# A change to a kernel

A Trainium2 kernel in raw Bass. Each change is traced through the code before it is run; then its result is given, and at the end why.

## The inputs

From the reference program:

~~~python
kernel_name = 'mk_decoder_postln_d2_seqx_r8_ce7ea5'
~~~

The reference program's inputs, by name, type and shape:

~~~text
x: float32 [4, 256, 256]
ctx_512: float32 [4, 256, 64]
L0_attn_Wqkv: float32 [768, 256]
L0_attn_bqkv: float32 [768]
L0_attn_Wout: float32 [256, 256]
L0_attn_bout: float32 [256]
L0_xattn_W_k: float32 [64, 64]
L0_xattn_b_k: float32 [64]
L0_xattn_ln_gamma: float32 [256]
L0_xattn_ln_beta: float32 [256]
L0_ffn_W_g: float32 [1024, 256]
L0_ffn_W_u: float32 [1024, 256]
L0_ffn_W_d: float32 [256, 1024]
L1_attn_wq: float32 [256, 2048]
L1_attn_bq: float32 [2048]
L1_attn_wkv: float32 [256, 1024]
L1_attn_bkv: float32 [1024]
L1_attn_wo: float32 [2048, 256]
L1_xattn_Wq: float32 [256, 256]
L1_xattn_Wkv_expand: float32 [512, 64]
L1_xattn_Wout: float32 [256, 256]
L1_ffn_gate_w: float32 [16, 256]
L1_ffn_expert_bias: float32 [16]
L1_ffn_w_gate: float32 [16, 128, 256]
L1_ffn_w_up: float32 [16, 128, 256]
L1_ffn_w_down: float32 [16, 256, 128]
L1_ffn_sw_gate: float32 [128, 256]
L1_ffn_sw_up: float32 [128, 256]
L1_ffn_sw_down: float32 [256, 128]
~~~

## The kernel

This version passes the check below. Parts that the changes do not touch are left out, as marked.

~~~python
from contextlib import ExitStack
import numpy as np
import concourse.bass as bass
from concourse import mybir
F32 = mybir.dt.float32
F32R = mybir.dt.float32r
BF16 = mybir.dt.bfloat16
U32 = mybir.dt.uint32
ACT = mybir.ActivationFunctionType
ALU = mybir.AluOpType
AX = mybir.AxisListType
P = 128
B, S, D = 4, 256, 256
TILES = B * S // P
C = D // P
NH, HD = 16, 16
# ... lines 17 to 19 left out
E, I, TOPK = 16, 128, 4
# ... lines 21 to 25 left out
UN = 12
UW = 12
N_P, N_PT = 4, 3
N_E = 4
T_LAG = 13
SH = T_LAG + 2
KQ, KT = 3 * HD, 3 * HD + 1
class Steps:
    def __init__(self, sem):
        self.sem = sem
# ... lines 36 to 50 left out
def build(nc, t, stop=6):
    ctx = ExitStack()
    with ctx:
        def sb(name, shape, dt=F32):
            return ctx.enter_context(nc.sbuf_tensor(name, shape, dt))
        def sem(name):
            return ctx.enter_context(nc.semaphore(name))
        X = sb("X", [P, TILES, D])
# ... lines 59 to 64 left out
        mv = sb("mv", [P, B, 2, 2])
        veps = sb("veps", [P, B, 2])
        rstd = sb("rstd", [P, B, 2])
        mhalf = sb("mhalf", [P, 8])
        wqkv = sb("wqkv", [P, C, 3 * D])
        wout = sb("wout", [P, C, D])
        bqk = sb("bqk", [P, 4])
        bqs = sb("bqs", [P, 2])
        bv = sb("bv", [P, D])
        bout = sb("bout", [P, D])
# ... lines 75 to 81 stand in the diff
        pbuf = sb("pbuf", [P, 2 * N_E, 512])
        prob, probT, pexp = pbuf[:, 0:N_P, :], pbuf[:, N_P:N_P + N_PT, :], pbuf[:, :, :].rearrange("p (n e) k -> p n e k", e=2)
        nmx = sb("nmx", [P, 2, 2, 4, 2])
        mT = sb("mT", [NH, 2, P], F32R)
        ones = sb("ones", [NH, P], F32R)
        ou = sb("ou", [P, 512])
        orv = sb("orv", [P, 16])
        aq = sb("aq", [P, 2, D])
        nmax = sb("nmax", [P, N_P, 4])
        rsum = sb("rsum", [P, N_P, 4])
# ... lines 92 to 132 left out
        top = sb("top", [P, TILES, 8])
        topi = sb("topi", [P, TILES, 8], U32)
        topf = sb("topf", [P, TILES, 8])
        iota = sb("iota", [P, E])
        csum = sb("csum", [P, TILES])
        cinv = sb("cinv", [P, TILES])
        cw = sb("cw", [P, TILES, E + 1])
        cwe = sb("cwe", [P, 2, TILES])
        with ExitStack() as early:
            def sb_early(name, shape, dt=F32):
                return early.enter_context(nc.sbuf_tensor(name, shape, dt))
# ... lines 144 to 148 left out
            vw = sb_early("vw", [P, TILES, DW])
            aw = sb_early("aw", [P, 2, QPG, S], F32R)
        XTr = sb("XTr", [P, 2, C, B * S], F32R)
        hid = sb("hid", [P, 4, 2, 512], F32R)
        wr = sb("wr", [P, 2, 2, 3 * D], F32R)
        sc_ = sb("sc_", [P, TILES, E])
        sel = sb("sel", [P, TILES, E])
        eq = sb("eq", [P, TILES, TOPK, E])
        pick = sb("pick", [P, TILES, E])
        cws = sb("cws", [P, TILES, E])
        stk_flat = stk[:, :, :, :, :].rearrange("p r a h s -> p (r a h s)")
        wo_parts_ = stk_flat[:, 0:2 * QPG * D].rearrange("p (a n) -> p a n", a=2)
# ... lines 161 to 167 stand in the diff
        def bank(name):
            return ctx.enter_context(nc.psum_tensor(name, [P, 512], F32))
        pSS, pTT = (ctx.enter_context(nc.psum_tensor(name, [P, 2, 512], F32)) for name in ("pS", "pTO"))
        pS = [pSS[:, 0, :], pSS[:, 1, :]]
# ... lines 172 to 178 stand in the diff
        vn_zeroed = sem("values_zeroed")
# ... lines 180 to 186 stand in the diff
        passed = {e: sem("passed_" + e) for e in ("dve", "pe", "pool", "sp")}
        score = Steps(sem("score_done"))
        maxed = Steps(sem("max_done"))
        exped = Steps(sem("exp_done"))
        recip = Steps(sem("recip_done"))
        normed = Steps(sem("norm_done"))
        transp = Steps(sem("transpose_done"))
        copied = Steps(sem("probT_done"))
        pved = Steps(sem("pv_done"))
        oread = Steps(sem("out_read"))
# ... lines 197 to 268 left out
        def stack(which, e, rows, b, pr, cols):
            return stk[64 * e:64 * e + rows, slot(b), 0 if which == "q" else 1, pr, cols]
# ... lines 271 to 276 left out
        def slot_uses(sub, b):
            return BATCHES_AT[sub] // 2 + b // 2
        def half_at(sub, b, half):
            return 2 * (BATCHES_AT[sub] + b) + half
        def by_head(ap, kind):
            return ap.rearrange("p (h k) -> p h k", h=4 if kind == "first" else 2)
        FIRST_STEP = -13
        WIDE_AT = 67 + SH
        WIDE_FROM = 83 + SH
        WIDE_READY = 89 + SH
        STEPS_END = {0: WIDE_FROM + 34 if stop > 3 else WIDE_READY, 4: (B - 1) * UN + 23 + SH}
        FRONT_STEPS = 24
# ... lines 289 to 294 stand in the diff
            return None
        def f_unit(o, at):
            return (o - at) // 2 if 0 <= o - at < 8 and (o - at) % 2 == 0 else None
        PASSES = [(0, 0), (1, 0), (0, 1)]
        W_PIECES = ([(ww[:, c * 512 + m * 256:c * 512 + m * 256 + 256], wq_parts[:, :, c, m * 256:m * 256 + 256])
                     for c in range(C) for m in range(2)]
                    + [(ww[:, 1024:1536].rearrange("p (c n) -> p c n", c=C)[:, :, 0:P], wk_parts)])
        WO_PIECES = [(ww[:, 1536 + D * h:1536 + D * (h + 1)], wo_parts_[:, :, D * h:D * (h + 1)]) for h in range(QPG)]
        SECOND_AT = {"first": WIDE_READY - WIDE_FROM, "middle": 0, "last": 0}
        DELAY = {"first": SECOND_AT["first"] - 1, "middle": 0, "last": 0}
# ... lines 305 to 341 left out
        block = ctx.enter_context(nc.Block())
        @block.tensor
        def _(pe):
# ... lines 345 to 365 left out
            def max_scores(sub, b, j):
                half, kind = S_KINDS[j]
                if j % 3 == 0:
                    pe.wait_ge(stacked[slot(b)][half], 64 * (slot_uses(sub, b) + 1))
# ... lines 370 to 383 left out
            def turned_scores(sub, b, j):
                half, kind = T_KINDS[j]
                if j % 3 == 0:
                    pe.wait_ge(m_land[slot(b)][half], 32 * (slot_uses(sub, b) + 1))
# ... lines 388 to 453 left out
            def project(sub, b, what):
# ... lines 455 to 458 left out
                if sub == 4 and b == 0:
                    pe.wait_ge(ld["x2"], 48)
                if sub == 0 and b == 0:
                    pe.wait_ge(ld[what], 16)
# ... lines 463 to 473 left out
            def project_values(sub, b):
                if sub == 0 and b == 0:
                    pe.wait_ge(ld["v"], 16)
# ... lines 477 to 486 left out
            def out_projection(sub, b, wo):
                if sub == 0 and b == 0:
                    pe.wait_ge(ld["a0"], 64)
# ... lines 490 to 496 left out
            def gated_softmax(b, o):
                bs = slice(b * S, (b + 1) * S)
                if o == 18:
                    if b == 0:
                        pe.wait_ge(ld["ctx"], 16)
# ... lines 502 to 508 left out
                if o == 20:
                    pe.wait_ge(x_done[0], b + 1)
                    transpose_batch(X[:, 2 * b:2 * b + 2, :], "x1T", b)
                if o == 22:
                    result(pe, "x1T", b)
                    result(pe, "kv", b)
                    bank, n = take("ctx", b)
# ... lines 516 to 518 left out
                if o == 24:
                    result(pe, "ctx", b)
# ... lines 521 to 525 left out
            def feed_forward(b, o):
# ... lines 527 to 529 left out
                for at, which in ((36, "gate"), (37, "up")):
                    k = f_unit(o, at)
                    if k is not None:
# ... lines 533 to 536 left out
                        bank, n = take(which, b, k)
                        for c in range(C):
                            a = pe.matmul(bank[:, :], qT[:, c, (k // 2) * P:(k // 2 + 1) * P],
                                          sgu[:, 0 if which == "gate" else 1, c, (k % 2) * 512:(k % 2 + 1) * 512],
# ... lines 541 to 559 left out
                    a.then_inc(gfull[n], 1)
            def gate_up(v, q):
                s, half = (q // 2) % 2, q % 2
                pe.wait_ge(e_silu.sem, e_silu.free(v, 2))
                pe.wait_ge(e_h.sem, e_h.free(v, 2))
                for u, bank in ((0, pS[half]), (1, (pT, pG[2])[half])):
                    for m, (pw, px) in enumerate(PASSES * C):
                        c = m // 3
                        o = u * D + c * P
                        a = pe.matmul(bank[:, :], wr[:, s, pw, o:o + P], XTr[:, px, c, half * 512:(half + 1) * 512],
# ... lines 570 to 579 stand in the diff
                    if o == -10:
# ... lines 581 to 586 stand in the diff
                        if o == 6 * half + 7:
                            turn_max(sub, b, half)
                        if o == T_LAG + 6 * half + 9:
                            turn_out(sub, b, half)
                    if o == SH + 15:
                        for half in range(2):
                            result(pe, "oT", sub, b, half)
                        pe.wait_ge(n_inv, 2 * half_at(sub, b, 1) + 2)
                        transpose_batch(aq, "aT", sub, b)
                    if o == SH + 17:
# ... lines 597 to 601 left out
                    if o == LAST_AT[sub] and stop > (3 if sub == 0 else 5):
                        pe.wait_ge(x_done[2 if sub == 0 else 4], b + 1)
                        transpose_batch(X[:, 2 * b:2 * b + 2, :], "last", sub, b)
# ... lines 605 to 610 left out
                if sub == 0 and stop > 3 and WIDE_AT <= s < WIDE_AT + QPG + 2:
                    n = s - WIDE_AT
                    if n == 0:
# ... lines 614 to 617 left out
                        pe.wait_ge(ld["wv"], 48)
                    bank, g = take("wide", n)
                    project_wide(bank, 0, n).then_inc(gfull[g], 1)
            def stream(sub, start):
                for s in range(start, STEPS_END[sub]):
                    at = pair(sub, s)
                    if at is not None:
                        if sub == 0 and s == 0:
                            pe.wait_ge(consts, 10)
                        if sub == 4 and s == 0:
                            pe.wait_ge(exped.sem, exped.done(G * UW - 1))
                        max_scores(sub, *at)
                    at = pair(sub, s - T_LAG)
                    if at is not None:
                        if sub == 4 and s == T_LAG:
                            pe.wait_ge(copied.sem, copied.done(G * UW - 1))
                            pe.wait_ge(oread.sem, oread.done(G * 8 - 1))
                        turned_scores(sub, *at)
                    at = pair(sub, s - T_LAG - 6)
                    if at is not None and at[1] % 3 == 0:
                        weighted_values(sub, at[0], at[1] // 3)
                    if sub == 0 and stop > 3 and s >= WIDE_FROM:
                        wide_step("first", 0, s - WIDE_FROM)
                    background(sub, s)
            def wide_step(phase, g, k):
                u0, o0 = g * UW, g * 8
                if k == 0:
                    for m in range(QPG + 2):
                        if phase == "first":
                            result(pe, "wide", m)
                        elif m >= QPG:
# ... lines 649 to 684 left out
                for what, m in wide_projection(phase, k):
# ... lines 686 to 691 left out
                    if m == QPG + 1:
                        pe.wait_ge(ld["wv"], g * 48 + (48 if what == "second" else 96))
                    bank, n = take_wide(what, m)
                    project_wide(bank, 1 if what == "second" else 0, m).then_inc(gfull[n], 1)
            def project_wide(bank, half, n):
                if n <= QPG:
                    for m, (pw, px) in enumerate(PASSES * C):
                        c = m // 3
                        w = wq_parts[:, pw, c, n * P:(n + 1) * P] if n < QPG else wk_parts[:, pw, c, :]
# ... lines 701 to 711 left out
            stream(0, FIRST_STEP)
            if stop > 3:
# ... lines 714 to 719 left out
                for k in range(WIDE_STEPS["last"]):
                    wide_step("last", G - 1, k)
                    if k >= FRONT_STEPS + FIRST_STEP and stop > 4:
                        background(4, k - FRONT_STEPS)
            if stop > 4:
                stream(4, WIDE_STEPS["last"] - FRONT_STEPS)
            if stop > 5:
                pe.wait_ge(ld["e"], 32)
# ... lines 728 to 756 left out
                            pe.wait_ge(down_parts, i * 4 + (q + 2))
                        down(i * 4 + q, q)
                pe.wait_ge(down_parts, 2 * E + 2)
                for q in range(2):
                    down(2 * E + q, q)
        @block.sync
        def _(sp):
            def load(dst, src, key):
                sp.dma_start(dst, src).then_inc(ld[key], 16)
            def store_stacks(sub, b):
# ... lines 767 to 775 stand in the diff
                             qr[:, b % 2, :, :, :].bitcast(F32).rearrange("p m x s -> p m (x s)")).then_inc(q_out[b % 2], 16)
            def ones_row(b):
                sp.wait_ge(consts, 8)
                for e in range(2):
                    sp.dma_start(stk[64 * e + KQ:64 * e + KT, slot(b), 1, :, :].bitcast(F32)
                                 .rearrange("p h (t k) -> p (h t) k", t=2), ones[:, :].bitcast(F32)).then_inc(ones_set[slot(b)], 16)
            def load_stacks(sub, b, half):
                n = BATCHES_AT[sub] + b
                if b >= 2:
                    sp.wait_ge(n_turn.sem, n_turn.done(pair_at(sub, b - 2, 3 * half + 2)))
                elif half == 0:
                    if sub == 4:
                        if b == 0:
                            sp.wait_ge(w_used, G)
                        else:
                            for batch in range(B):
                                wide_full(sp, "last", G - 1, "out", batch)
# ... lines 793 to 799 stand in the diff
                    src = qkd[n, w].rearrange("(pr e d) x s -> e (d x) pr s", e=2, d=HD)
                    for e in range(2):
                        sp.dma_start(stk[64 * e:64 * e + KQ, slot(b), w, prs, :].bitcast(F32),
                                     src[e, :, prs, :]).then_inc(stacked[slot(b)][half], 16)
            def load_max(sub, b, half):
                result(sp, "mT", sub, b, half)
                for e in range(2):
                    dst = stk[64 * e + KQ:64 * e + KT, slot(b), 0, 4 * half:4 * half + 4, :].bitcast(F32)
                    sp.dma_start(dst.rearrange("p a (t q) -> p (a t) q", t=2),
# ... lines 809 to 819 stand in the diff
            def load_group_qk(g):
                load(ww[:, 0:1024], t["wwide"][g, :, 0:1024].rearrange("o p n -> p (o n)"), "wqk")
                load(ww[:, 1024:1536].rearrange("p (c n) -> p c n", c=C)[:, :, 0:P],
                     t["wwide"][g, :, 1024:1536].rearrange("o p (c n) -> p (o c) n", c=C)[:, :, 0:P], "wqk")
            def load_group_v(g):
                load(ww[:, 1024:1536].rearrange("p (c n) -> p c n", c=C)[:, :, P:2 * P],
                     t["wwide"][g, :, 1024:1536].rearrange("o p (c n) -> p (o c) n", c=C)[:, :, P:2 * P], "wv")
                load(bw[:, :], t["bwide"][g, :, :].rearrange("o p n -> p (o n)"), "wv")
                load(bvw[:, :], t["bvwide"][g, :].rearrange("o n -> (o n)").partition_broadcast(P), "wv")
# ... lines 829 to 846 stand in the diff
            load(bk[:, :], t["bk"].rearrange("(l o) -> l o", o=1), "a0")
            load(bkb[:, :], t["bk"].partition_broadcast(P), "x1")
            load(gam[:, :], t["gamma"].partition_broadcast(P), "x1")
            load(bet[:, :], t["beta"].partition_broadcast(P), "x1")
            load(raw[:, 0, :, :], t["wgT"].rearrange("(c p) n -> p c n", p=P), "f")
# ... lines 852 to 858 stand in the diff
            load(xo[:, :, :], t["xoT"].rearrange("(c p) n -> p c n", p=P), "x2")
            load(gw[:, :, :], t["gateT"].rearrange("(c p) n -> p c n", p=P), "e")
            load(eb[:, :], t["ebias"].partition_broadcast(P), "e")
            load_group_qk(slice(0, 1))
            load_group_v(slice(0, 1))
            load_group_out(slice(0, 1))
            stream(0, 9, STEPS_END[0])
            if stop > 3:
                with sp.Fori(1, G) as g:
                    sp.wait_ge(w_lo, g * 5)
                    sp.sem_inc(passed["sp"], 1)
                    load_group_qk(bass.ds(g, 1))
                    sp.wait_ge(wo_lo, g * 4)
                    sp.sem_inc(passed["sp"], 1)
                    load_group_out(bass.ds(g, 1))
                    sp.wait_ge(w_used, g)
                    sp.wait_ge(w_bias, g * 2 + START)
                    sp.sem_inc(passed["sp"], 1)
                    load_group_v(bass.ds(g, 1))
            if stop > 5:
# ... lines 879 to 885 stand in the diff
                        sp.wait_ge(gu_parts, i * 4 + (2 * s - 2))
                        sp.wait_ge(down_parts, i * 4 + (2 * s - 2))
                        sp.sem_inc(passed["sp"], 1)
                        load(we[:, s, :], t["wexp"][bass.ds(i * 2 + s, 1), :, :].rearrange("o p n -> p (o n)"), f"exp{s}")
                sp.wait_ge(gu_parts, 2 * E - 2)
                sp.wait_ge(down_parts, 2 * E - 2)
                load(we[:, 0, :], t["wexp"][E, :, :], "exp0")
            out = t["out"].rearrange("(t p) d -> p t d", p=P)
            for tiles, batches in ((slice(0, 4), 2), (slice(4, 6), 3), (slice(6, 8), 4)):
                sp.wait_ge(x_done[stop - 1], batches)
                sp.dma_start(out[:, tiles, :], X[:, tiles, :]).then_inc(stored, 16)
            sp.wait_ge(stored, 48)
        @block.gpsimd
        def _(pool):
# ... lines 900 to 927 left out
            def low_piece(piece, n, high_done, low_done):
                x, dst = piece
                pool.wait_ge(high_done, n + 1)
                pool.tensor_tensor(dst[:, 1], x, dst[:, 0], ALU.subtract).then_inc(low_done, 1)
            def parts(x, dst, k, sem_):
                high, low = (dst[:, w] for w in range(2))
                pool.tensor_copy(high, x).then_inc(sem_, 1)
                pool.wait_ge(sem_, k + 1)
                pool.tensor_tensor(low, x, high, ALU.subtract).then_inc(sem_, 1)
            def low_activations(sub, b, xt):
                bs = slice(b * S, (b + 1) * S)
                low_piece((XT[:, :, bs], xt[:, :, :, bs]), b, xt_hi[sub], xt_lo[sub])
            def split(e, s, cols, done):
                pool.sem_inc(passed["pool"], 1)
                parts(we[:, s, cols], wr[:, s, :, cols], 2 * e, done)
            GU, DOWN = slice(0, 2 * D), slice(2 * D, 3 * D)
            def low_part(low, x, high, which, sub, b):
# ... lines 945 to 959 stand in the diff
                    if sub == 4 and o == 22 and stop > 5:
                        low_activations(4, b, XTr)
                    if sub == 0 and stop > 1:
                        if o == 26:
                            pool.wait_ge(x1_step, 9 * b + 3)
                            pool.tensor_tensor(xrs[:, :], xve[:, :], mhalf[:, 0:2], ALU.pow).then_inc(x1_rstd, 1)
                        if o == 29:
                            ln_root(1, b)
                    if sub == 0 and stop > 2:
                        if o == 31:
# ... lines 970 to 975 left out
                if sub == 4 and stop > 5 and s in (16, 22, 28, 34):
                    k = (s - 16) // 6
                    if k % 2 == 0:
                        pool.wait_ge(ld[f"exp{k // 2}"], 16)
                    split(k // 2, k // 2, *((GU, gu_parts), (DOWN, down_parts))[k % 2])
            def stream(sub, start):
                for s in range(start, STEPS_END[sub]):
                    background(sub, s)
                    if sub == 0 and stop > 3 and s >= WIDE_FROM:
                        wide_step("first", 0, s - WIDE_FROM)
# ... lines 986 to 994 left out
            stream(0, FIRST_STEP)
            if stop > 3:
# ... lines 997 to 999 left out
                for k in range(WIDE_STEPS["last"]):
                    wide_step("last", G - 1, k)
                    if k >= FRONT_STEPS + FIRST_STEP and stop > 4:
# ... lines 1003 to 1006 left out
            if stop > 4:
                stream(4, WIDE_STEPS["last"] - FRONT_STEPS)
            if stop > 5:
                def split_gu(e, s):
                    pool.wait_ge(ld[f"exp{s}"], e * 8 + (16 - 8 * s))
# ... lines 1012 to 1026 left out
        def _(act):
# ... lines 1028 to 1035 left out
            def exp_unit(u0, u, kind):
                act.wait_ge(maxed.sem, maxed.done(u0 + u))
                act.wait_ge(transp.sem, transp.free(u0 + u, N_P))
                src, dst = by_head(pS[u % 2], kind), by_head(prob[:, u % N_P, :], kind)
                for h in range(src.shape[1]):
                    e = act.activation(dst[:, h, :], src[:, h, :], ACT.Exp, bias=nmax[:, u % N_P, h:h + 1],
# ... lines 1042 to 1049 left out
            def copy_out(sub, b, half):
# ... lines 1051 to 1053 left out
                elif sub == 4 or b > 0:
                    full(act, "oT", *((sub, b - 1) if b > 0 else (0, B - 1)), 1)
                act.activation(ou[:, :], pO[0][:, :], ACT.Copy).then_inc(n_out.sem, 1)
            def copy_aT(sub, b):
                if b >= 2:
                    full(act, "out", sub, b - 2)
                elif sub == 4:
                    full(act, "out", 0, b + 2)
                bank, n = full(act, "aT", sub, b)
                act.activation(an[:, b % 2, :, :], bank[:, :].rearrange("p (c s) -> p c s", c=C),
                               ACT.Copy).then_inc(gread[n], 1)
            def queries_or_keys(sub, b, which):
# ... lines 1066 to 1081 stand in the diff
                            a = act.activation(dst[:, m, :], bank[:, m * S:(m + 1) * S], ACT.Identity, bias=bias, scale=scale)
                    else:
                        a = act.activation(dst[:, :, :], bank[:, :].rearrange("p (m s) -> p m s", m=2), ACT.Copy, scale=scale)
                a.then_inc(gread[g], 1)
            def copy_xT(b, *key):
                bank, n = full(act, *key)
                act.activation(XT[:, :, b * S:(b + 1) * S], bank[:, :].rearrange("p (c s) -> p c s", c=C),
                               ACT.Copy).then_inc(gread[n], 1)
            def gated_softmax(b, o):
                if o == 19:
                    if b == 0:
                        act.wait_ge(ld["a0"], 64)
# ... lines 1094 to 1097 left out
                if o == 23:
                    bank, n = full(act, "ctx", b)
# ... lines 1100 to 1126 left out
            def sign_weights(s):
                if s == 0:
                    act.wait_ge(ld["f"], 64)
                if s < 4:
                    act.activation(sgu[:, s // 2, s % 2, :], raw[:, s // 2, s % 2, :], ACT.Sign).then_inc(signs, 1)
                else:
                    part = slice(4 * (s - 4), 4 * (s - 3))
                    act.activation(wd[:, part, :], wd_raw[s - 4], ACT.Sign).then_inc(signs, 1)
            def silu_half(v, q):
                act.wait_ge(e_gu.sem, e_gu.done(v))
                act.wait_ge(e_h.sem, e_h.free(v, 2))
                act.activation(sg[:, q % 2, :], pS[q % 2], ACT.Silu).then_inc(e_silu.sem, 1)
            def hidden_high(v, q):
                act.wait_ge(e_h.sem, e_h.done(v))
# ... lines 1141 to 1151 stand in the diff
                    if o == SH + 16:
                        copy_aT(sub, b)
                    if sub == 0 and stop > 1:
                        gated_softmax(b, o - SH)
                    if sub == 0 and stop > 2:
                        feed_forward(b, o - SH)
                    if o == LAST_AT[sub] + 1 and stop > (3 if sub == 0 else 5):
                        copy_xT(b, "last", sub, b)
                    if o == LAST_AT[sub] + 2 and stop > (3 if sub == 0 else 5):
                        if sub == 0 and b == 0:
                            act.wait_ge(n_turn.sem, n_turn.done(B * PAIRS - 1))
                        result(act, "last", sub, b)
                        bs = slice(b * S, (b + 1) * S)
                        act.activation((xt_wide if sub == 0 else XTr)[:, 0, :, bs], XT[:, :, bs],
                                       ACT.Copy).then_inc(xt_hi[sub], 1)
                if sub == 4 and stop > 5 and s == 55 + SH:
                    silu_half(0, 0)
                if sub == 4 and stop > 5 and s == 57 + SH:
                    hidden_high(0, 0)
                if sub == 0 and stop > 2 and 12 <= s < 18:
                    sign_weights(s - 12)
# ... lines 1173 to 1181 stand in the diff
                    bias_tables(0)
            def stream(sub, start):
                for s in range(start, STEPS_END[sub]):
                    at = pair(sub, s - T_LAG)
                    if at is not None:
                        if sub == 4 and s == T_LAG:
                            act.wait_ge(transp.sem, transp.done(G * UW - 1))
                            act.wait_ge(pved.sem, pved.done(G * UW - 1))
                        exp_turned(sub, *at)
                    background(sub, s)
                    if sub == 0 and stop > 3 and s >= WIDE_FROM:
                        wide_step("first", 0, s - WIDE_FROM)
            def bias_tables(g):
                act.wait_ge(ld["wv"], g * 48 + 48)
# ... lines 1196 to 1203 left out
            def high_piece(piece, done):
                x, dst = piece
                act.activation(dst[:, 0], x, ACT.Copy).then_inc(done, 1)
            def wide_step(phase, g, k):
                u0 = g * UW
                if 1 <= k < 5:
                    if k == 1:
                        act.wait_ge(ld["wo"], g * 16 + 16)
# ... lines 1212 to 1217 left out
                if 0 <= p < 5 and phase != "last":
                    if p == 0:
                        act.wait_ge(ld["wqk"], g * 32 + 64)
# ... lines 1221 to 1240 left out
            act.wait_ge(ld["bqk"], 16)
            act.activation(bqs[:, :], bqk[:, 0:2], ACT.Copy, scale=HD ** -0.5).then_inc(bias_q, 1)
            act.wait_ge(bias_q, 1)
            stream(0, FIRST_STEP)
            if stop > 3:
# ... lines 1246 to 1250 left out
                for k in range(WIDE_STEPS["last"]):
                    if k >= FRONT_STEPS + FIRST_STEP and stop > 4:
                        background(4, k - FRONT_STEPS)
                    wide_step("last", G - 1, k)
            if stop > 4:
                stream(4, WIDE_STEPS["last"] - FRONT_STEPS)
# ... lines 1257 to 1268 left out
        def _(dve):
# ... lines 1270 to 1276 left out
            def max_narrow(sub, b, j):
# ... lines 1278 to 1281 left out
                dst = nmx[:, half, :, :, 0] if kind == "first" else nmx[:, half, :, 2 * kind:2 * kind + 2, 1]
                dve.reduce_max(dst, pSS[:, :, :].rearrange("p e (h k) -> p e h k", h=4 if kind == "first" else 2), AX.X,
                               negate=True).then_inc(n_max.sem, 1)
            def copy_max(sub, b, half):
                if BATCHES_AT[sub] + b > 0:
                    before = (sub, b - 1) if b > 0 else (0, B - 1)
                    dve.wait_ge(m_land[slot(before[1])][half], 32 * (slot_uses(*before) + 1))
                bank, n = full(dve, "mT", sub, b, half)
                dve.tensor_copy(mT[:, half, :], bank[0:NH, 0:P]).then_inc(gread[n], 1)
            def divide_out(sub, b, half):
# ... lines 1292 to 1303 left out
                for q in range(2):
                    dst = aq[:, q, half * P:(half + 1) * P].rearrange("p (c e d) -> p e c d", e=2, d=HD)
                    a = dve.tensor_tensor(dst, v[:, :, q, :, 0:HD],
# ... lines 1307 to 1310 left out
            def max_unit(u0, u, kind):
                dve.wait_ge(score.sem, score.done(u0 + u))
                v = by_head(pS[u % 2], kind)
                dve.reduce_max(nmax[:, u % N_P, 0:v.shape[1]], v, AX.X, negate=True).then_inc(maxed.sem, 1)
# ... lines 1315 to 1323 left out
            def ln_stats(sub, b):
# ... lines 1325 to 1329 left out
                for q in range(2):
                    a = dve.bn_stats(stat[:, b, q, :], X[:, 2 * b + q, :])
# ... lines 1332 to 1338 left out
            def ln_apply(sub, b):
                dve.wait_ge(ln_rstd[sub], b + 1)
                for q in range(2):
                    a = dve.tensor_scalar(X[:, 2 * b + q, :], X[:, 2 * b + q, :], mv[:, b, q, 0:1], rstd[:, b, q:q + 1],
                                          ALU.subtract, ALU.mult)
                a.then_inc(x_done[sub], 1)
            def add_out(sub, b):
                if sub == 0 and b == 0:
                    dve.wait_ge(ld["a0"], 64)
                    dve.wait_ge(ld["x1"], 48)
                bank, n = full(dve, "out", sub, b)
                xb = X[:, 2 * b:2 * b + 2, :]
                dve.tensor_tensor(xb, bank[:, :].rearrange("p (t d) -> p t d", t=2), xb, ALU.add).then_inc(gread[n], 1)
                result(dve, "out", sub, b)
                if sub == 0:
                    dve.tensor_tensor(xb, xb, bout[:, :].unsqueeze(1).broadcast_to([P, 2, D]),
# ... lines 1355 to 1360 left out
            def values(sub, b):
                if b >= 2:
                    dve.wait_ge(n_pv.sem, n_pv.done(half_at(sub, b - 1, 0) - 1))
                elif sub == 4:
                    dve.wait_ge(n_pv.sem, n_pv.done(2 * B - 1))
                dve.wait_ge(vn_zeroed, 2)
                if sub == 0 and b == 0:
                    dve.wait_ge(ld["bv"], 16)
                bank, n = full(dve, "v", sub, b)
                src = bank[:, :].rearrange("p (t h d) -> p t h d", t=2, d=HD)
                for q in range(2):
                    dst = vn[:, b % 2, q, :, 0:HD]
                    if sub == 0:
                        a = dve.tensor_tensor(dst, src[:, q], bv[:, :].rearrange("p (h d) -> p h d", d=HD), ALU.add)
                    else:
                        a = dve.tensor_copy(dst, src[:, q])
                a.then_inc(gread[n], 1)
            def gated_softmax(b, o):
                at = 9 * b
                if o == 19:
                    if b > 0:
                        full(dve, "ctx", b - 1)
# ... lines 1383 to 1400 left out
                if o == 27:
# ... lines 1402 to 1413 left out
                    dve.reduce_max(xnm[:, :], z[:, :, :], AX.X, negate=True).then_inc(x1_step, 1)
                if o == 29:
# ... lines 1416 to 1418 left out
                    for q in range(2):
                        a = dve.scalar_tensor_tensor(X[:, 2 * b + q, :], z[:, q, :], xri[:, q:q + 1],
                                                     X[:, 2 * b + q, :], ALU.mult, ALU.add)
# ... lines 1422 to 1426 left out
            def feed_forward(b, o):
                at = 11 * b
                if o == 31:
# ... lines 1430 to 1432 left out
                    for q in range(2):
                        a = dve.bn_stats(fst[:, q, :], X[:, 2 * b + q, :])
# ... lines 1435 to 1441 left out
                if o == 32:
                    dve.wait_ge(f_rstd, b + 1)
                    for q in range(2):
                        a = dve.tensor_scalar(xn[:, q, :], X[:, 2 * b + q, :], fmv[:, q, 0:1], frs[:, q:q + 1],
# ... lines 1446 to 1448 left out
                    dve.reduce_max(amax[:, :], xn[:, :, :], AX.X, apply_absolute_value=True).then_inc(f_step, 1)
# ... lines 1450 to 1483 left out
                if o in (44, 48):
                    q = (o - 44) // 4
                    bank, n = full(dve, "down", b, q)
                    dve.tensor_tensor(X[:, 2 * b + q, :], bank[:, 0:D], X[:, 2 * b + q, :], ALU.add).then_inc(gread[n], 1)
# ... lines 1488 to 1490 left out
                        ln_stats(2, b)
                if o == 49:
                    ln_apply(2, b)
            def hidden(v, q):
                dve.wait_ge(e_silu.sem, e_silu.done(v))
                dve.wait_ge(e_hi.sem, e_hi.free(v, 2))
                dve.wait_ge(e_lo.sem, e_lo.free(v, 2))
                dve.tensor_tensor(pr[:, q % 2, :], (pT, pG[2][:, :])[q % 2], sg[:, q % 2, :], ALU.mult).then_inc(e_h.sem, 1)
            def hidden_low(v, q):
                dve.wait_ge(e_h.sem, e_h.done(v))
# ... lines 1501 to 1507 stand in the diff
                    if sub == 4 and o == -12:
# ... lines 1509 to 1514 stand in the diff
                        if o == 6 * half + 8:
                            copy_max(sub, b, half)
                        if o == T_LAG + 6 * half + 10:
                            divide_out(sub, b, half)
                    o -= SH
                    if o == 18:
                        add_out(sub, b)
                    if o == 19:
                        ln_apply(sub, b)
                    if sub == 0 and stop > 1:
# ... lines 1525 to 1538 left out
            def stream(sub, start):
                for s in range(start, STEPS_END[sub]):
                    at = pair(sub, s)
                    if at is not None:
                        max_narrow(sub, *at)
                    background(sub, s)
                    if sub == 0 and stop > 3 and s >= WIDE_FROM:
                        wide_step("first", 0, s - WIDE_FROM)
            def wide_step(phase, g, k):
# ... lines 1548 to 1589 left out
                if b is not None:
# ... lines 1591 to 1593 left out
                    xb = X[:, 2 * b:2 * b + 2, :]
                    dve.tensor_tensor(xb, bank[:, :].rearrange("p (t d) -> p t d", t=2), xb, ALU.add).then_inc(gread[n], 1)
# ... lines 1596 to 1606 left out
            stream(0, FIRST_STEP)
            if stop > 3:
# ... lines 1609 to 1613 left out
                for k in range(WIDE_STEPS["last"]):
                    if k >= FRONT_STEPS + FIRST_STEP and stop > 4:
# ... lines 1616 to 1622 left out
            if stop > 4:
                stream(4, WIDE_STEPS["last"] - FRONT_STEPS)
            if stop > 5:
                dve.wait_ge(ld["e"], 32)
                for n in (0, 1):
                    g_result(dve, base[5][n], n)
                wide = [P, TILES, E]
                dve.tensor_tensor(sel[:, :, :], sc_[:, :, :], eb[:, :].unsqueeze(1).broadcast_to(wide), ALU.add).then_inc(e_step, 1)
                dve.wait_ge(e_step, 1)
                for q in range(TILES):
# ... lines 1633 to 1635 left out
                for q in range(TILES):
# ... lines 1637 to 1647 left out
                dve.tensor_reduce(pick[:, :, :], eq[:, :, :, :].rearrange("p t k e -> p t e k"), AX.X, ALU.add).then_inc(e_step, 1)
# ... lines 1649 to 1651 left out
                dve.tensor_reduce(csum[:, :], cws[:, :, :], AX.X, ALU.add).then_inc(e_step, 1)
# ... lines 1653 to 1658 left out
                def combine(v, q):
                    for n in range(2):
                        bank = g_wait(dve, down_k(v, n), n)
                        dve.wait_ge(gread[n], down_k(v, n))
                        for w in range(2):
                            tile = 4 * (q % 2) + 2 * n + w
                            a = dve.scalar_tensor_tensor(X[:, tile, :], bank[:, w * D:(w + 1) * D],
                                                         cwe[:, (q // 2) % 2, tile:tile + 1], X[:, tile, :],
# ... lines 1667 to 1701 left out
def layouts(a):
# ... lines 1703 to 1712 left out
    out = {
# ... lines 1714 to 1716 left out
        "bqk": a["L0_attn_bqkv"][:2 * D].reshape(4, P).T,
        "bv": a["L0_attn_bqkv"][2 * D:],
# ... lines 1719 to 1750 left out
~~~

## The check

Each version is built for the chip and then run in the instruction-level simulator with its race detector on. The run must end, and the outputs must be finite and agree with the reference within bounds. A version can fail by a data race, a semaphore race, a deadlock, NaN or inf, wrong values, a read of memory that it has not written, or a refusal by the build. The simulator fills memory that was never written with NaN and refuses most reads of bytes that still belong to an earlier tile.

## Change 1, to the kernel above

~~~diff
--- before.py
+++ after.py
@@ -75,7 +75,7 @@
         qf = sb("qf", [P, C, S])
         kf = sb("kf", [P, C, S])
         qr = sb("qr", [P, 2, C, 2, S], F32R)
-        kr = sb("kr", [P, C, 2, S], F32R)
+        kr = sb("kr", [P, 2, C, 2, S], F32R)
         stk = sb("stk", [P, 2, 2, 8, S], F32R)
         vn = sb("vn", [P, 2, 2, NH, 32])
         an = sb("an", [P, 2, C, S])
@@ -161,7 +161,7 @@
         aw_low = stk_flat[:, 2 * QPG * D:4 * QPG * D].rearrange("p (b h s) -> p b h s", b=2, h=QPG)
         xt_wide = stk_flat[:, 4 * QPG * D:].rearrange("p (a c n) -> p a c n", a=2, c=C)
         wq_parts = qr[:, :, :, :, :].rearrange("p b c a s -> p (b c a s)").rearrange("p (a c n) -> p a c n", a=2, c=C)
-        wk_parts = kr[:, :, :, 0:P].rearrange("p c a n -> p a c n")
+        wk_parts = kr[:, 0, :, :, 0:P].rearrange("p c a n -> p a c n")
         wd_raw = (kw[:, :].rearrange("p (w d) -> p w d", d=D), vw[:, :, :].rearrange("p t (h d) -> p (t h d)", h=1)
                   .rearrange("p (w d) -> p w d", d=D))
         raw = qw[:, :, :].rearrange("p (u c) n -> p u c n", u=2)
@@ -172,7 +172,7 @@
         pT = pTT[:, 0, :]
         pO = [bank("pO0"), pTT[:, 1, :]]
         pG = [bank("pG0"), bank("pG1"), bank("pG2")]
-        ld = {k: sem("loaded_" + k) for k in ("x0", "x", "k", "q", "v", "bqk", "bv", "a0", "x1", "ctx", "f", "w", "x2", "e",
+        ld = {k: sem("loaded_" + k) for k in ("xb0", "xb1", "xb2", "xb3", "k", "q", "v", "bqk", "bv", "a0", "x1", "ctx", "f", "w", "x2", "e",
                                               "wqk", "wv", "wo", "exp0", "exp1")}
         consts = sem("consts")
         ones_set = [sem(f"stack{r}_ones_set") for r in range(2)]
@@ -180,7 +180,7 @@
         gfull = [sem(f"general{n}_full") for n in range(3)]
         gread = [sem(f"general{n}_read") for n in range(3)]
         qk_low = sem("qk_low")
-        k_out = sem("keys_in_dram")
+        k_out = [sem(f"keys{w}_in_dram") for w in range(2)]
         q_out = [sem(f"queries{w}_in_dram") for w in range(2)]
         stacked = [[sem(f"stack{r}{half}_landed") for half in range(2)] for r in range(2)]
         m_land = [[sem(f"max{r}{half}_landed") for half in range(2)] for r in range(2)]
@@ -289,6 +289,8 @@
         LAST_AT = {0: 50 + SH, 4: 20 + SH}
         def tasks(sub, s):
             return [(b, s - UN * b) for b in range(B)]
+        def early(s):
+            return [(b, s - 3 * b) for b in range(B)]
         def pair(sub, s):
             if 0 <= s < B * UN and s % 2 == 0:
                 return s // UN, s % UN // 2
@@ -570,10 +572,10 @@
                                       start=m == 0, stop=m == 3 * C - 1)
                 a.then_inc(e_gu.sem, 1)
             def background(sub, s):
-                for b, o in tasks(sub, s):
+                for b, o in early(s):
                     if o == -11:
                         if sub == 0:
-                            pe.wait_ge(ld["x" if b else "x0"], 16)
+                            pe.wait_ge(ld[f"xb{b}"], 16)
                         else:
                             pe.wait_ge(x_done[3], b + 1)
                         transpose_batch(X[:, 2 * b:2 * b + 2, :], "xT", sub, b)
@@ -581,6 +583,7 @@
                         project(sub, b, "k")
                     if o == -9:
                         project(sub, b, "q")
+                for b, o in tasks(sub, s):
                     if o == 5:
                         project_values(sub, b)
                     for half in range(2):
@@ -767,9 +770,9 @@
                 n = BATCHES_AT[sub] + b
                 keys, queries = (qkd[n, w].rearrange("(m p) x s -> p m x s", p=P) for w in (1, 0))
                 sp.wait_ge(qk_low, 2 * n + 1)
-                sp.dma_start(keys[:, :, 0], kr[:, :, 0].bitcast(F32)).then_inc(k_out, 16)
+                sp.dma_start(keys[:, :, 0], kr[:, b % 2, :, 0].bitcast(F32)).then_inc(k_out[b % 2], 16)
                 sp.dma_start(keys[:, :, 1:3].rearrange("p m x s -> p m (x s)"),
-                             kr[:, :, :, :].bitcast(F32).rearrange("p m x s -> p m (x s)")).then_inc(k_out, 16)
+                             kr[:, b % 2, :, :, :].bitcast(F32).rearrange("p m x s -> p m (x s)")).then_inc(k_out[b % 2], 16)
                 sp.wait_ge(qk_low, 2 * n + 2)
                 sp.dma_start(queries[:, :, 2], qr[:, b % 2, :, 0].bitcast(F32)).then_inc(q_out[b % 2], 16)
                 sp.dma_start(queries[:, :, 0:2].rearrange("p m x s -> p m (x s)"),
@@ -793,7 +796,7 @@
                         ones_row(b)
                     sp.wait_ge(ones_set[slot(b)], BATCHES_AT[sub] // B * 32 + 32)
                 if half == 0:
-                    sp.wait_ge(k_out, 32 * n + 32)
+                    sp.wait_ge(k_out[b % 2], 32 * slot_uses(sub, b) + 32)
                     sp.wait_ge(q_out[b % 2], 32 * slot_uses(sub, b) + 32)
                 prs = slice(4 * half, 4 * half + 4)
                 for w in (1, 0):
@@ -809,11 +812,15 @@
                                  mT[8 * e:8 * e + 8, half, :].bitcast(F32)).then_inc(m_land[slot(b)][half], 16)
             def stream(sub, start, end):
                 for s in range(start, end):
-                    for b, o in tasks(sub, s):
+                    for b, o in early(s):
                         if o == -6:
                             store_stacks(sub, b)
+                        if o == -5 and b < 2:
+                            load_stacks(sub, b, 0)
+                            load_stacks(sub, b, 1)
+                    for b, o in tasks(sub, s):
                         for half in range(2):
-                            if o == 6 * half - 5:
+                            if o == 6 * half - 5 and b >= 2:
                                 load_stacks(sub, b, half)
                             if o == 6 * half + 8:
                                 load_max(sub, b, half)
@@ -829,18 +836,20 @@
             def load_group_out(g):
                 load(ww[:, 1536:2560], t["wwide"][g, :, 1536:2560].rearrange("o p n -> p (o n)"), "wo")
             x = t["x"].rearrange("(t p) d -> p t d", p=P)
-            load(X[:, 0:2, :], x[:, 0:2, :], "x0")
+            load(X[:, 0:2, :], x[:, 0:2, :], "xb0")
             w = t["wqkvT"].rearrange("(c p) n -> p c n", p=P)
             load(wqkv[:, :, D:2 * D], w[:, :, D:2 * D], "k")
             load(bqk[:, :], t["bqk"], "bqk")
             load(wqkv[:, :, 0:D], w[:, :, 0:D], "q")
+            for b in range(1, B):
+                load(X[:, 2 * b:2 * b + 2, :], x[:, 2 * b:2 * b + 2, :], f"xb{b}")
+            for b in range(2):
+                ones_row(b)
+            stream(0, -6, -1)
             load(wqkv[:, :, 2 * D:3 * D], w[:, :, 2 * D:3 * D], "v")
             load(bv[:, :], t["bv"].partition_broadcast(P), "bv")
-            load(X[:, 2:TILES, :], x[:, 2:TILES, :], "x")
             load(cx[:, :], t["ctxT"], "ctx")
-            for b in range(2):
-                ones_row(b)
-            stream(0, -6, 0)
+            stream(0, -1, 4)
             load(bout[:, :], t["bout"].partition_broadcast(P), "a0")
             load(wout[:, :, :], t["woutT"].rearrange("(c p) n -> p c n", p=P), "a0")
             load(wk[:, :], t["wkT"], "a0")
@@ -852,7 +861,7 @@
             load(raw[:, 1, :, :], t["wuT"].rearrange("(c p) n -> p c n", p=P), "f")
             for part in range(2):
                 load(wd_raw[part], t["wdT"].rearrange("(c p) n -> p c n", p=P)[:, 4 * part:4 * part + 4, :], "f")
-            stream(0, 0, 9)
+            stream(0, 4, 9)
             load(pes[:, :, :], t["pe"], "w")
             load(xq[:, :, :], t["xqT"].rearrange("(c p) n -> p c n", p=P), "x2")
             load(xkv[:, :], t["xkvT"], "x2")
@@ -879,7 +888,7 @@
                 for s in range(2):
                     load(we[:, s, :], t["wexp"][s, :, :], f"exp{s}")
             if stop > 4:
-                stream(4, -6, STEPS_END[4])
+                stream(4, FIRST_STEP, STEPS_END[4])
             if stop > 5:
                 with sp.Fori(1, E // 2) as i:
                     for s in range(2):
@@ -945,15 +954,16 @@
                 result(pool, which, sub, b)
                 pool.tensor_tensor(low, x[:, :, :], high, ALU.subtract).then_inc(qk_low, 1)
             def background(sub, s):
-                for b, o in tasks(sub, s):
+                for b, o in early(s):
                     if sub == 4 and o == -13:
                         ln_root(3, b)
+                    if o == -8:
+                        low_part(kr[:, b % 2, :, 1], kf, kr[:, b % 2, :, 0], "k", sub, b)
+                    if o == -7:
+                        low_part(qr[:, b % 2, :, 1], qf, qr[:, b % 2, :, 0], "q", sub, b)
+                for b, o in tasks(sub, s):
                     if sub == 0 and o == 52 + SH and stop > 3:
                         low_activations(0, b, xt_wide)
-                    if o == -8:
-                        low_part(kr[:, :, 1], kf, kr[:, :, 0], "k", sub, b)
-                    if o == -7:
-                        low_part(qr[:, b % 2, :, 1], qf, qr[:, b % 2, :, 0], "q", sub, b)
                     o -= SH
                     if o == 18:
                         ln_root(sub, b)
@@ -1066,16 +1076,13 @@
                 n = BATCHES_AT[sub] + b
                 if sub == 4 and b < 2:
                     act.wait_ge(w_used, G)
-                if which == "q":
-                    if slot_uses(sub, b) > 0:
-                        act.wait_ge(q_out[b % 2], 32 * slot_uses(sub, b))
-                elif n > 0:
-                    act.wait_ge(k_out, 32 * n)
+                if slot_uses(sub, b) > 0:
+                    act.wait_ge((q_out if which == "q" else k_out)[b % 2], 32 * slot_uses(sub, b))
                 if n > 0:
                     act.wait_ge(qk_low, 2 * n - (1 if which == "k" else 0))
                 bank, g = full(act, which, sub, b)
                 scale = HD ** -0.5 if which == "q" else 1.0
-                for dst in (qf, qr[:, b % 2, :, 0]) if which == "q" else (kf, kr[:, :, 0]):
+                for dst in (qf, qr[:, b % 2, :, 0]) if which == "q" else (kf, kr[:, b % 2, :, 0]):
                     if sub == 0:
                         for m in range(2):
                             bias = bqs[:, m:m + 1] if which == "q" else bqk[:, 2 + m:3 + m]
@@ -1141,11 +1148,12 @@
                 act.wait_ge(gfull[1], down_k(v - 4) + 1)
                 act.activation(hid[:, q % 4, 0, :], pr[:, q % 2, :], ACT.Copy).then_inc(e_hi.sem, 1)
             def background(sub, s):
-                for b, o in tasks(sub, s):
+                for b, o in early(s):
                     if o == -9:
                         queries_or_keys(sub, b, "k")
                     if o == -8:
                         queries_or_keys(sub, b, "q")
+                for b, o in tasks(sub, s):
                     for half in range(2):
                         if o == T_LAG + 6 * half + 8:
                             copy_out(sub, b, half)
@@ -1173,9 +1181,9 @@
                 if sub == 0 and stop > 3 and 53 <= s < 58:
                     if s == 53:
                         act.wait_ge(ld["wqk"], 32)
-                        act.wait_ge(k_out, 32 * B)
                         for w in range(2):
                             act.wait_ge(q_out[w], 32 * (B // 2))
+                            act.wait_ge(k_out[w], 32 * (B // 2))
                     high_piece(W_PIECES[s - 53], w_hi)
                 if sub == 0 and stop > 3 and s == 60:
                     act.wait_ge(ld["w"], 16)
@@ -1501,7 +1509,7 @@
                 dve.wait_ge(e_hi.sem, e_hi.done(v))
                 dve.tensor_tensor(hid[:, q % 4, 1, :], pr[:, q % 2, :], hid[:, q % 4, 0, :], ALU.subtract).then_inc(e_lo.sem, 1)
             def background(sub, s):
-                for b, o in tasks(sub, s):
+                for b, o in early(s):
                     if sub == 4 and o == -13:
                         wide_read(dve, "last", G - 1, "out", b)
                         ln_stats(3, b)
@@ -1509,6 +1517,7 @@
                         ln_apply(3, b)
                     if o == -10:
                         copy_xT(b, "xT", sub, b)
+                for b, o in tasks(sub, s):
                     if o == 6:
                         values(sub, b)
                     for half in range(2):
~~~

### Trace

1. Hunks in order.
- `kr` becomes `[P, 2, C, 2, S]`.
- `wk_parts` takes `kr[:, 0]`.
- The `ld` keys `x0` and `x` become `xb0`..`xb3`.
- `k_out` becomes two semaphores.
- `early(s)` gives `(b, s - 3*b)`.
- PE moves transpose, k and q projection to `early`.
- SP `store_stacks` reads `kr[:, b % 2]` and increments `k_out[b % 2]`; `load_stacks` waits on it.
- SP stream: stores go to `early`; the loads of b < 2 sit at early o == -5, and b >= 2 stays in `tasks`.
- SP prologue: loads are reordered and the stream is cut at -1, 4 and 9; sub 4 starts at `FIRST_STEP`.
- Pool, ACT and DVE: `low_part`, `queries_or_keys`, `copy_xT`, and the sub-4 layer norm of stage 3 move to `early`.
- ACT waits at s == 53 use both `k_out`.

2. Names. `early` was the `ExitStack` of `with ExitStack() as early:`, and `def early(s)` rebinds it in the same function. `sb_early` reads the name when called; its printed calls (`vw`, `aw`) are inside the `with`, which keeps its own exit method. The rebinding comes afterwards and does no harm. Whether an omitted line still names `ld["x"]` cannot be seen; the printed uses are replaced.

3. Shapes and space. `kr[:, b % 2, :, 0]` is [P, C, S], the shape `kr[:, :, 0]` had. `kr[:, 0, :, :, 0:P]` is [P, 2, 2, 128], as before. Growth is 2·2·256·4 = 4096 bytes per partition and three semaphores; neither total can be formed from the printed lines.

4. Step table for sub 0. PE: b=0 at -11, -10, -9; b=1 at -8, -7, -6; b=2 at -5, -4, -3; b=3 at -2, -1, 0. DVE `copy_xT` is at -10, -7, -4, -1. ACT k/q: -9/-8, -6/-5, -3/-2, 0/1. Pool low parts: -8/-7, -5/-4, -2/-1, 1/2. Batches never share a step on an engine, so the order is k0, q0, k1, q1 and onward, the order that the `qk_low` counts assume.

5. Can ACT overwrite `kf` or `kr` too soon? `kf` is single: for k of batch n, ACT waits `qk_low >= 2*n - 1`, which is the previous k subtraction. At n=1 that is 1, at n=3 it is 5. `kr[:, 0]` is rewritten by b=2, after `k_out[0] >= 32*1`; batch 0 posts two DMAs of 16. Sub 4 b=0 has `slot_uses` 2 (with four batches before it) and waits 64, batches 0 and 2. No reader of the old half remains.

6. Can a `k_out` wait be met by the wrong DMAs? Batch 0's load wants 32, when only batch 0 has stored on that semaphore: batch 2's store needs ACT's batch 2, itself waiting for 32. Batch 2's load wants 64, all four DMAs. The full count is what the Trainium skill's DMA page asks for before data is taken as landed. Two DMAs share a semaphore, but every wait is for the sum of all that were issued.

7. SP order, for a hang. `stream(0, -6, -1)` does store 0 at -6, load 0 at -5, store 1 at -3 and load 1 at -2. Store 1 waits `qk_low` 3 and 4, so PE must reach -6 and Pool -4. Those need `xb1`, `k`, `q` and `bqk`, all issued before. `ones_row` needs `consts` 8, and `load_stacks` needs `ones_set` 32, posted by the two DMAs of `ones_row`, now ahead. The later loads `v`, `bv` and `ctx` are first waited for at PE step 5, DVE step 6 and PE o == 18. No circle there.

8. `stream(0, -1, 4)`: store 2 at s=0 wants `qk_low` 6, store 3 at s=3 wants 8. PE's last early task, q of b=3, is in step 0 after `max_scores(0, 0, 0)`, which needs `stacked` 64 from load 0, already issued. ACT finishes q3 at step 1, Pool at 2. The `a0` loads come after, and their printed waits are at much later steps. Steps 4 to 8 and onward follow without a gap or repeat.

9. Stacks. Does loading b=1 at -2 rather than 7 overwrite anything? In sub 0 each of the two slots is fresh. b=2 stays at s=19 and b=3 at 31, after `n_turn.done(pair_at(sub, b - 2, 3 * half + 2))`. Their stores left at 0 and 3, and `qkd[n, w]` is separate for each n, so the data keeps in DRAM.

10. X and XT. `X[:, 2b:2b+2]` is loaded by its own semaphore and PE waits `ld[f"xb{b}"]`, count 16, before the transpose; the later `add_out` follows through the attention chain. `XT` has a column range for each b, so early writing of four batches clobbers no one; `project_values` still reads at 5 + 12b, and the "last" copy overwrites later still.

11. Wide phase. ACT puts weights into `wq_parts` and then `wk_parts` (`kr[:, 0]`) from s=53 on, after `k_out[w]` and `q_out[w]` reach 64: two batches of 32 each. All stores of the four batches are done. For sub 4, ACT's `w_used` wait for b < 2 covers the PE reads of `wk_parts` before b=0 rewrites it.

12. Sub 4, the new timing in the "last" loop. DVE does `wide_read` and `ln_stats(3, b)` at k = 11 + 3b; PE waits `x_done[3] >= b + 1` at k = 13 + 3b: 13, 16, 19, 22. The wide out of batch b has to be issued by PE before that. Its step is in omitted lines. `UW` = 12 units over 4 batches is 3 units a batch. The loop feeds `stream(4, WIDE_STEPS["last"] - FRONT_STEPS)`, which must begin at or below 0 for pair 0, so the loop has at most 24 steps. That suggests one unit a step and a spacing of 3, matching `3 * b`, but it is inference. This stays the main doubt, as does the interleaving of the three `pG` banks there.

13. SP in sub 4. Load b=1 at early -2 waits `wide_full` for all four outs. Does anything before those outs need SP beyond that point? ACT's b=2 wants `k_out[0]` 96, posted by store 0; b=3 wants `k_out[1]` 96, posted by store 1 at -3, ahead of load 1. Load 0 waits only `w_used`. Starting at -13 adds empty steps, since the first early SP action is at -6.

14. Layer norm order in sub 4. `ln_stats(3, b)` now runs at -13, -10, -7 and -4; `ln_stats(4, 0)` belongs to o = 18 after `SH`, s = 33 or so. All of stage 3 precedes stage 4 as before, and `mv`, `rstd` and `stat` are indexed by b.

15. Weighing. No printed line gives a race or wrong value: the riskiest new access is ACT writing `kr[:, 0]` for batch 2 three steps before scoring begins, closed by `act.wait_ge((q_out if which == "q" else k_out)[b % 2], 32 * slot_uses(sub, b))`. What could still fail is a hang in the "last" wide loop if outs come too late, then a refusal over space. The forecast is a pass.

Verdict before the run: it passes the check (chance of passing: 73 in 100).

### Result

The version passed the check. It also gave the right result on a Trainium2 chip.

## Why change 1 passed

A near version failed with a semaphore race:

~~~text
SemaphoreRace: PE (I-90) waits for semaphore $101 loaded_x >= 16, which can be met by SP (I-3693) (incremented it to 16) and also by SP (I-3695) (incremented it to 48): on hardware the wait may pass after either.
~~~

From that version to this one:

~~~diff
--- before.py
+++ after.py
@@ -173,5 +173,5 @@
         pO = [bank("pO0"), pTT[:, 1, :]]
         pG = [bank("pG0"), bank("pG1"), bank("pG2")]
-        ld = {k: sem("loaded_" + k) for k in ("x0", "x", "k", "q", "v", "bqk", "bv", "a0", "x1", "ctx", "f", "w", "x2", "e",
+        ld = {k: sem("loaded_" + k) for k in ("xb0", "xb1", "xb2", "xb3", "k", "q", "v", "bqk", "bv", "a0", "x1", "ctx", "f", "w", "x2", "e",
                                               "wqk", "wv", "wo", "exp0", "exp1")}
         consts = sem("consts")
@@ -576,5 +576,5 @@
                     if o == -11:
                         if sub == 0:
-                            pe.wait_ge(ld["x" if b else "x0"], 16 * max(b, 1))
+                            pe.wait_ge(ld[f"xb{b}"], 16)
                         else:
                             pe.wait_ge(x_done[3], b + 1)
@@ -837,5 +837,5 @@
                 load(ww[:, 1536:2560], t["wwide"][g, :, 1536:2560].rearrange("o p n -> p (o n)"), "wo")
             x = t["x"].rearrange("(t p) d -> p t d", p=P)
-            load(X[:, 0:2, :], x[:, 0:2, :], "x0")
+            load(X[:, 0:2, :], x[:, 0:2, :], "xb0")
             w = t["wqkvT"].rearrange("(c p) n -> p c n", p=P)
             load(wqkv[:, :, D:2 * D], w[:, :, D:2 * D], "k")
@@ -843,5 +843,5 @@
             load(wqkv[:, :, 0:D], w[:, :, 0:D], "q")
             for b in range(1, B):
-                load(X[:, 2 * b:2 * b + 2, :], x[:, 2 * b:2 * b + 2, :], "x")
+                load(X[:, 2 * b:2 * b + 2, :], x[:, 2 * b:2 * b + 2, :], f"xb{b}")
             for b in range(2):
                 ones_row(b)
~~~

One place where this change could break was the early input load. With batches 1 to 3 now transposed at PE steps -8, -5 and -2, each needs its own slice of `X` in turn. The change issues three loads, `load(X[:, 2 * b:2 * b + 2, :], ..., f"xb{b}")`, and PE waits `pe.wait_ge(ld[f"xb{b}"], 16)`. Each `xb` semaphore has one DMA and one value, 16, so only that batch's load can meet the wait.

The near version put all three loads on `x` and waited `16 * max(b, 1)`: 16, 32 and 48. The message says PE's wait for `loaded_x >= 16`, batch 1's, can be met by SP (I-3693), which brought it to 16, or SP (I-3695), which brought it to 48. Nothing between the three loads waits for an earlier one.

The deciding rule is in the Trainium skill's DMA page and agrees with the message: a DMA's engines finish independently, so with several DMAs in flight on one semaphore a count short of their sum may be filled by a later one; one semaphore per in-flight slot avoids that. Before the change one `x` load covered batches 1 to 3, so its single 16 was unambiguous. The near version on a chip: not run.

The trace in hindsight. The forecast was right. Step 10 decided the nearest risk: "its own semaphore and PE waits ... count 16", though it did not say that a shared count would race. Step 6 applied the same rule to `k_out`, and its sums hold: 32, then 64, with batch 2's store gated behind batch 0's 32. Recounted, a sentence of step 13 is false as written: it says "Load 0 waits only `w_used`", but `load_stacks` also waits there for `ones_set`, `k_out[0]` and `q_out[0]`; those are filled by DMAs that SP has already issued, so its conclusion stands. Step 12 rested on left-out lines and an admitted inference about the wide outs (one unit a step, a spacing of 3); the pass shows no hang there, and the chip run gave the right result. Steps 2 and 3 left omitted names and totals open; the successful build settles both.

To carry over. When one load is split into several DMAs that are in flight together and each piece gets its own wait, check that each piece has its own semaphore, since rising thresholds on a shared one do not name the DMA that landed.
